# A change to a kernel

A Trainium2 kernel in raw Bass. Each change is traced through the code before it is run; then its result is given, and at the end why.

## The inputs

The reference program's inputs, by name, type and shape:

~~~text
x: float32 [4, 1024, 512]
ctx_768: float32 [4, 1024, 384]
L0_xattn_Wq: float32 [512, 1024]
L0_xattn_Wk: float32 [384, 1024]
L0_xattn_Wv: float32 [384, 1024]
L0_xattn_Wo: float32 [1024, 512]
L0_xattn_bo: float32 [512]
L0_xattn_gamma: float32 [512]
L0_xattn_beta: float32 [512]
L1_xattn_norm_w: float32 [512]
L1_xattn_wq: float32 [512, 512]
L1_xattn_wkv: float32 [384, 1024]
L1_xattn_wout: float32 [512, 512]
~~~

## The kernel

This version passes the check below. Parts that the changes do not touch are left out, as marked.

~~~python
from contextlib import ExitStack
import numpy as np
import concourse.bass as bass
from concourse import mybir
F32 = mybir.dt.float32
F32R = mybir.dt.float32r
F16 = mybir.dt.float16
ALU = mybir.AluOpType
ACT = mybir.ActivationFunctionType
AX = mybir.AxisListType
B, S, D, DC = 4, 1024, 512, 384
P = 128
TT = S // P
HALF = 512
HT = HALF // P
XC, CC = D // P, DC // P
HEADS = 16
D0, D1 = 64, D // HEADS
G0, G1 = P // D0, P // D1
TURNS0, TURNS1 = HEADS // G0, HEADS // G1
KT = S // P
LN_EPS = RMS_EPS = 1e-5
L2_EPS = 1e-12
QK_SCALE = 64.0
RING = 8
BANKS = 3
C_RING = 2
TURN = [(b, l, p) for b in range(B) for l in (0, 1) for p in range((TURNS0, TURNS1)[l])]
N_TURNS = len(TURN)
HEADS_OF = [(G0, G1)[l] for _, l, _ in TURN]
WIDTH_OF = [(D0, D1)[l] for _, l, _ in TURN]
UNITS_OF = [g // 2 for g in HEADS_OF]
ORDER = ((0, 0), (0, 1), (1, 0), (1, 1), (2, 0), (2, 1), (3, 0), (3, 1), (4, 0), (4, 1), (5, 0), (5, 1),
         (6, 0), (7, 0), (6, 1), (7, 1), (8, 0), (9, 0), (8, 1), (9, 1), (10, 0), (10, 1), (11, 0), (11, 1))
HALVES = [(b * (TURNS0 + TURNS1) + t, n) for b in range(B) for t, n in ORDER]
HALF_NO = {half: i + 1 for i, half in enumerate(HALVES)}
def first_turn(b, l):
    return TURN.index((b, l, 0))
class Entry:
    def __init__(self, kind, t, i=0):
        self.kind, self.t, self.i = kind, t, i
        self.full = self.act = self.dve = self.high = self.rope = None
        self.banks, self.before = (), ()
        self.cols = P
WORK = ("R", "T", "q", "k", "v", "kr", "qr", "kT", "qT", "den", "den_end", "out", "ct", "xt")
ACT_FREES = ("T", "v", "den", "ct", "xt")
HIGHS = ("q", "k", "kT", "qT")
def E(kind, t, *which):
    return [Entry(kind, t, i) for i in (which or (0,))]
def rowmaxes(t, half):
    return [Entry("R", t, (half, n, qt)) for n in range(2) for qt in range(HT)]
def transposed(l, b, half, *cs):
    return [Entry("xt", (b, l), (c, half)) for c in cs]
def context(b, *ts):
    s = []
    for t in ts:
        s += E("ct", b, t)
        if b > 0 and t + C_RING < TT:
            s += E("load_c", b, t + C_RING)
    return s
class Step:
    def __init__(self, t=None, n=None, kts=(), late=False):
        self.t, self.n, self.kts, self.late = t, n, kts, late
        self.first, self.early, self.fill, self.rest = [], [], [], []
def layer0_beside(b, p, n, t):
    nx, ah = t + 1, t + 2
    if p < 6:
        if n == 0:
            return [E("T", t, 1) + (E("k", nx, 1) if p == 0 and b > 0 else []), E("q", nx, 1), E("v", nx, 0), E("v", nx, 1)]
        return [E("T", nx, 0), E("q", ah, 0), E("k", ah, 0), E("k", ah, 1)]
    t6, t7, t8, t9 = (b * (TURNS0 + TURNS1) + i for i in (6, 7, 8, 9))
    return {(6, 0): [E("T", t6, 1), E("q", t7, 1), E("v", t7, 0), E("v", t7, 1) + E("T", t7, 0)],
            (7, 0): [[], E("kr", t8, 0), E("kr", t8, 1), []],
            (6, 1): [E("T", t7, 1), [], [], E("kT", t8, 0, 1) + E("norm_a", (b, 1), 0) + E("kr", t9, 0)],
            (7, 1): [E("norm_b", (b, 1), 0) + E("v", t8, 0) + transposed(1, b, 0, 0, 1, 2, 3) + E("qr", t8, 0),
                     E("v", t8, 1) + E("kr", t9, 1), E("qT", t8, 0), []]}[p, n]
def layer1_beside(b, p, n):
    t8, t9, t10, t11, t12, t13 = (b * (TURNS0 + TURNS1) + i for i in range(8, 14))
    s = {(0, 0): [E("qr", t9, 0), E("v", t9, 0), [], E("v", t9, 1), E("kT", t9, 0), E("kT", t9, 1),
                  E("qT", t9, 0) + E("norm_a", (b, 1), 1), E("norm_b", (b, 1), 1)],
         (1, 0): [transposed(1, b, 1, 0, 1), transposed(1, b, 1, 2, 3), E("qr", t8, 1), E("kr", t10, 0), [], E("qT", t8, 1),
                  E("qr", t9, 1), []],
         (0, 1): [E("kr", t10, 1), [], [], E("qT", t9, 1) + E("qr", t10, 0), [], [], E("qr", t10, 1), []],
         (1, 1): [E("v", t10, 0), [], E("v", t10, 1), E("kT", t10, 0, 1), E("kr", t11, 0), E("qT", t10, 0), [], []],
         (2, 0): [E("qT", t10, 1) + E("kr", t11, 1), E("v", t11, 0), [], E("v", t11, 1), E("qr", t11, 0), E("kT", t11, 0),
                  E("kT", t11, 1), []],
         (2, 1): [E("qr", t11, 1), [], [], E("qT", t11, 0), [], E("qT", t11, 1), [], []],
         (3, 0): [[] for _ in range(8)],
         (3, 1): [[] for _ in range(8)]}[p, n]
    more = ()
    if b < B - 1:
        more = {(1, 0): ((1, E("load_x", b + 1, 0, 1) + E("load_c", b + 1, *range(C_RING))),),
                (0, 1): ((4, E("norm_a", (b + 1, 0), 0)), (5, E("norm_b", (b + 1, 0), 0))),
                (1, 1): ((6, E("norm_a", (b + 1, 0), 1)), (7, E("norm_b", (b + 1, 0), 1))),
                (2, 0): ((4, context(b + 1, 0)), (5, context(b + 1, 1)), (6, context(b + 1, 2)), (7, context(b + 1, 3))),
                (2, 1): ((1, context(b + 1, 4)), (2, context(b + 1, 5)), (3, context(b + 1, 6)), (4, context(b + 1, 7)),
                         (6, transposed(0, b + 1, 0, 0, 1)), (7, transposed(0, b + 1, 0, 2, 3))),
                (3, 0): ((0, E("k", t12, 0)), (1, E("k", t12, 1)), (2, E("q", t12, 0)), (3, transposed(0, b + 1, 1, 0, 1)),
                         (4, transposed(0, b + 1, 1, 2, 3)), (6, E("q", t12, 1))),
                (3, 1): ((0, E("v", t12, 0)), (2, E("v", t12, 1)), (4, E("T", t12, 0)), (7, E("k", t13, 0) + E("q", t13, 0))),
                }.get((p, n), ())
    for at, entries in more:
        s[at] += entries
    return s
def maxima_beside(t, n):
    b, l, p = TURN[t]
    if l == 1:
        if p < TURNS1 - 1 or b == B - 1:
            return [[]] * 8
        r = rowmaxes(t + 1, 0) + rowmaxes(t + 1, 1)
        ends = (0, 0, 0, 0, 1, 2, 3, 4, 5, 6, 7, 8, 9, 10, 12, 14, 16)
        return [r[ends[8 * n + i]:ends[8 * n + i + 1]] for i in range(8)]
    for_turn, half = {(6, 0): (t + 1, 0), (7, 0): (t, 1)}.get((p, n), (t + 1, n))
    if p > 5 and n == 1:
        return [[]] * 4
    r = rowmaxes(for_turn, half)
    return [r[2 * i:2 * i + 2] for i in range(4)]
def add_results(half, t, n, beside):
    b, l, p = TURN[t]
    outs = [Entry("out", t, n * HT + i) for i in range(HT)]
    if len(half) == 8:
        beside[0] += E("den", t, n)
        half[2].early += E("recip", t, n)
        half[4].early += E("norm_o", t, n)
        each = 2 if (l, p) == (0, TURNS0 - 1) else 1
        for i in range(HT // each):
            beside[4 + i][:0] = outs[i * each:(i + 1) * each]
        if (l, p) == (1, TURNS1 - 1) and n == 0 and b < B - 1:
            beside[7] += E("swap", b + 1, 0)
        return
    beside[0][:0] = E("den", t, n)
    half[1].early += E("recip", t, n)
    half[2].early += E("norm_o", t, n)
    if l == 1:
        beside[2][:0] = outs[0:2]
        beside[3][:0] = outs[2:4] + E("swap", b + 1, 1)
    elif (p, n) == (7, 0):
        beside[2][:0] = outs[0:2]
        beside[3][:0] = outs[2:4]
    else:
        beside[2][:0] = outs[0:1]
        beside[3][:0] = outs[1:2]
def make_plan():
    first = Step()
    r = rowmaxes(0, 0) + rowmaxes(0, 1)
    for i, e in enumerate(r):
        e.banks = (BANKS + i % 2 * 2, BANKS + i % 2 * 2 + 1)
    first.fill = (context(0, 0, 1, 2, 3) + E("norm_a", (0, 0), 0) + E("norm_b", (0, 0), 0) + E("k", 0, 0)
                  + transposed(0, 0, 0, 0, 1, 2, 3) + E("q", 0, 0) + E("norm_a", (0, 0), 1) + context(0, 4, 5, 6, 7)
                  + E("k", 0, 1) + E("norm_b", (0, 0), 1))
# ... lines 151 to 154 left out
    first.late = True
    steps = [first]
    for j, (t, n) in enumerate(HALVES):
        b, l, p = TURN[t]
        n_steps = 8 if l else 4
        beside = layer1_beside(b, p, n) if l else layer0_beside(b, p, n, t)
        maxima = maxima_beside(t, n)
        per = KT // n_steps
        half = [Step(t, n, tuple(range(i * per, i * per + per))) for i in range(n_steps)]
        half[-1].late = (l, p, n) == (0, 6, 0)
        if j > 0:
            add_results(half, *HALVES[j - 1], beside)
        if j > 1 and TURN[HALVES[j - 1][0]][1] == 0:
            t0, n0 = HALVES[j - 2]
            if TURN[t0][1] == 0 and (TURN[t0][2], n0) != (7, 0):
                for i in range(2):
                    beside[i] = E("out", t0, n0 * HT + 2 + i) + beside[i]
        for i, st in enumerate(half):
            st.first, st.rest = maxima[i][:-1], maxima[i][-1:]
            st.fill = beside[i]
        if (l, p, n) == (0, 6, 0):
            st.fill = st.fill[:1] + st.rest + st.fill[1:]
            st.rest = []
        steps += half
    end = Step()
    t = N_TURNS - 1
    end.fill = E("den_end", t, 1) + E("norm_o", t, 1) + E("out", t, 4, 5, 6, 7)
# ... lines 182 to 188 left out
PLAN = make_plan()
def in_order(st):
    return st.first + st.early + st.fill + st.rest
def on_vector(st):
    at = max([n for n, e in enumerate(st.fill) if e.kind in WORK], default=0)
    if st.rest and st.fill and st.fill[at].kind in HIGHS:
        return st.first + st.early, st.fill[:at] + st.rest + st.fill[at:]
    return st.first + st.early, st.fill + st.rest
def number():
    items = {}
    last = [None] * (BANKS + 4)
    n = {"full": 0, "act": 0, "dve": 0, "high": 0, "rope": 0}
    for st in PLAN:
        lasts = [e for e in st.fill if e.kind in WORK][-1:]
        for e in in_order(st):
            items[e.kind, e.t, e.i] = e
            if st.t is not None:
                e.cols = WIDTH_OF[st.t]
            if e.kind not in WORK:
                continue
            if e.kind == "R":
                e.banks = e.banks or (0, 1)
            else:
                free = range(BANKS)
                if st.rest:
                    free = (2,) if e in lasts else (0, 1)
                e.banks = (min(free, key=lambda b: (last[b].full if last[b] else 0, b)),)
            e.before = list({last[b].full: last[b] for b in e.banks if last[b]}.values())
            n["full"] += 1
            e.full = n["full"]
            if e.kind in ACT_FREES:
                n["act"] += 1
                e.act = n["act"]
            if e.kind in HIGHS:
                n["high"] += 1
                e.high = n["high"]
            if e.kind in ("kr", "qr"):
                n["rope"] += 1
                e.rope = n["rope"]
            for b in e.banks:
                last[b] = e
        for part in on_vector(st):
            for e in part:
                if e.kind in WORK and e.kind not in ACT_FREES:
                    n["dve"] += 1
                    e.dve = n["dve"]
    return items
ITEM = number()
UNIT = [(t, n, kt, u) for t, n in HALVES for kt in range(KT) for u in range(UNITS_OF[t])]
UNIT_NO = {unit: i for i, unit in enumerate(UNIT)}
ADD_NO = {}
# ... lines 240 to 242 left out
def half_no(t, n):
    return HALF_NO[t, n]
def buffer_of(t, n):
    return HALF_NO[t, n] % 2
def block_no(t, n, kt):
    return (half_no(t, n) - 1) * KT + kt + 1
def adds_after(t, n, kt, u):
    return ADD_NO[t, n, max(kt, 1), u]
def turn0_no(t):
    b, _, p = TURN[t]
    return b * TURNS0 + p
def norm_no(which, half):
    b, l = which
    return 4 * b + 2 * l + half + 1
def build(nc, rows, x, ctx_in, wq0, wk0, wv0, wo0, bo, gamma, beta, norm_w, wq1, wkv1, wout1,
          cos_t, sin_t, ident_t, out):
    kv1 = wkv1.rearrange("(c p) n -> p c n", p=P)
    WEIGHTS = ({"q": wq0.rearrange("(c p) n -> p c n", p=P), "k": wk0.rearrange("(c p) n -> p c n", p=P),
# ... lines 261 to 265 left out
    out_rows = out.rearrange("b (t p) d -> b p t d", p=P)
    def tokens(half):
        return slice(half * HALF, (half + 1) * HALF)
    def tile(t):
        return slice(t * P, (t + 1) * P)
    def tiles_of(half):
        return slice(half * HT, (half + 1) * HT)
    with ExitStack() as ctx:
        def sb(name, shape, dt=F32, scope=ctx):
            return scope.enter_context(nc.sbuf_tensor(name, shape, dt))
        def sem(name):
            return ctx.enter_context(nc.semaphore(name))
# ... lines 278 to 294 left out
        hT = sb("hT", [P, XC, S])
        cT = sb("cT", [P, CC, S])
        wq = [sb(f"wq{i}", [P, XC, P]) for i in range(2)]
        wk = [sb(f"wk{i}", [P, CC, P]) for i in range(2)]
        wv = [sb(f"wv{i}", [P, CC, P]) for i in range(2)]
# ... lines 300 to 311 left out
        raw = [sb(f"raw_{n}", [P, TT, G1, D1]) for n in ("k", "q")]
        turned = [sb(f"turned{i}", [P, HT, G1, D1]) for i in range(2)]
        squares = [sb(f"squares{i}", [P, HT * G1, D1]) for i in range(2)]
        sumsq = [sb(f"sumsq{i}", [P, HT * G1]) for i in range(2)]
# ... lines 316 to 327 left out
        scores = ctx.enter_context(nc.psum_tensor("scores", [P, 4, HALF], F32))
        o_acc = ctx.enter_context(nc.psum_tensor("o_acc", [P, HALF], F32))
        work = ctx.enter_context(nc.psum_tensor("work", [P, BANKS, HALF], F32))
# ... lines 331 to 341 left out
        w_in = {(n, i): sem(f"w{n}_in{i}") for n in ("q", "k", "v", "o") for i in range(2)}
# ... lines 343 to 351 left out
        dve_freed = sem("dve_freed")
# ... lines 353 to 365 left out
        squares_ok = sem("squares_ok")
        sum_step = sem("sum_step")
        sumsq_ok = sem("sumsq_ok")
        turn_step = sem("turn_step")
        scaled_ok = sem("scaled_ok")
        block = ctx.enter_context(nc.Block())
        def unit_slot(t, n, kt, u):
            return UNIT_NO[t, n, kt, u] % RING
        def unit_banks(t, n, kt, u):
            first = 2 * (UNIT_NO[t, n, kt, u] % 2)
            return slice(first, first + 2)
        def wait_freed(eng, e):
            if e.act is not None:
                eng.wait_ge(act_freed, e.act)
            else:
                eng.wait_ge(dve_freed, e.dve)
        def context_tile(b, t):
            if b == 0:
                return first_c[:, t, :], c_in[t * C_RING // TT], 16
            return c_ring[:, t % C_RING, :], c_in[t % C_RING], 16 * ((b - 1) * TT // C_RING + t // C_RING + 2)
        def maxima_banks(e):
            return work[:, 0:2, :] if e.banks[0] < BANKS else scores[:, e.banks[0] - BANKS:e.banks[1] - BANKS + 1, :]
# ... lines 388 to 405 left out
            def load_weights(t, n):
                b, l, p = TURN[t]
                kinds = {"q": ("q", "qr"), "k": ("k", "kr"), "v": ("v",), "o": ("out",)}[n]
                if t >= 2:
                    sp.wait_ge(work_full, max(e.full for e in ITEM.values() if e.t == t - 2 and e.kind in kinds))
                if n == "o":
                    src, dst = WEIGHTS[l]["o"][p * P:(p + 1) * P, :], wo[t % 2][:, :]
                else:
                    src, dst = WEIGHTS[l][n][:, :, p * P:(p + 1) * P], {"q": wq, "k": wk, "v": wv}[n][t % 2][:, :, :]
                sp.dma_start(dst, src).then_inc(w_in[n, t % 2], 16)
            def load_x(b, half):
                if b > 0:
                    sp.wait_ge(work_full, ITEM["xt", (b - 1, 1), (XC - 1, half)].full)
                sp.dma_start(stage[:, tiles_of(half), :], x_rows[b, :, tiles_of(half), :]).then_inc(x_in[half], 16)
            def load_context(b, t):
                if t >= C_RING:
                    sp.wait_ge(work_full, ITEM["ct", b, t - C_RING].full)
                elif b > 1:
                    sp.wait_ge(work_full, ITEM["ct", b - 1, TT - C_RING + t].full)
                dst, done, _ = context_tile(b, t)
                sp.dma_start(dst, c_rows[b, :, t, :]).then_inc(done, 16)
            def load_resid(b, half):
                sp.dma_start(resid[:, tiles_of(half), :], x_rows[b, :, tiles_of(half), :]).then_inc(resid_in[half], 16)
            def store(b, half):
                sp.wait_ge(dve_freed, ITEM["out", first_turn(b, 1) + TURNS1 - 1, half * HT + HT - 1].dve)
                sp.dma_start(out_rows[b, :, tiles_of(half), :], resid[:, tiles_of(half), :]).then_inc(stored[half], 16)
            def send_sums(t, n):
                g, d, no = HEADS_OF[t], WIDTH_OF[t], half_no(t, n)
                sp.wait_ge(act_freed, ITEM["den", t, n].act)
                sp.dma_start(rows[0, 0:g, tokens(n)], sums[0:(g - 1) * d + 1:d, :]).then_inc(den_out, 16)
                sp.wait_ge(den_out, 16 * no)
                sp.wait_ge(recip_ok, no - 1)
                with nc.allow_non_contiguous_dma("runs of four sums"):
                    sp.dma_start(den_t[:, 0:g, :], rows[0, 0:g, tokens(n)].rearrange("h (p j) -> p h j", j=HT)).then_inc(den_in, 16)
            def send_recips(t, n):
                g, no = HEADS_OF[t], half_no(t, n)
                sp.wait_ge(recip_ok, no)
                with nc.allow_non_contiguous_dma("runs of four reciprocals"):
                    sp.dma_start(rows[1, 0:g, tokens(n)].rearrange("h (p j) -> p h j", j=HT), recip_t[:, 0:g, :]).then_inc(recip_out, 16)
                sp.wait_ge(recip_out, 16 * no)
                sp.wait_ge(o_norm_ok, no - 1)
                for h in range(G1):
                    row = h * g // G1
                    sp.dma_start(recip[h * D1:(h + 1) * D1, :], rows[1, row:row + 1, tokens(n)].to_broadcast([D1, HALF])).then_inc(recip_in, 16)
            def entry(e):
                if e.kind == "den":
                    send_sums(e.t, e.i)
                elif e.kind == "recip":
                    send_recips(e.t, e.i)
                elif e.kind in ("load_q", "load_k", "load_v", "load_o"):
                    load_weights(e.t, e.kind[-1])
                elif e.kind == "load_c":
                    load_context(e.t, e.i)
                elif e.kind == "load_x":
                    load_x(e.t, e.i)
                elif e.kind == "swap":
                    store(e.t - 1, e.i)
                    sp.wait_ge(stored[e.i], 16 * e.t)
                    load_resid(e.t, e.i)
# ... lines 465 to 490 left out
        def _(pe):
            def claim(e):
                for before in e.before:
                    wait_freed(pe, before)
            def columns(e):
                return [slice(c, c + e.cols) for c in range(0, P, e.cols)]
            def part(t, r):
                return slice(t * P + r.start, t * P + r.stop)
            def rowmax(e):
                half, n, qt = e.i
                claim(e)
                pe.wait_ge(high_ok, ITEM["k", e.t, n].high)
                pe.wait_ge(high_ok, ITEM["q", e.t, half].high)
                par = e.t % 2
                for h in range(G0):
                    r = slice(h * D0, (h + 1) * D0)
                    mm = pe.matmul(maxima_banks(e)[:, h, :], high[0, "q", par][r, tile(half * HT + qt)], high[0, "k", par][r, tokens(n)],
                                   start=True, stop=True)
                mm.then_inc(work_full, 1)
            def scored(t, n, kt):
                par, l = t % 2, TURN[t][1]
                if kt == 0:
                    if l == 0:
                        wait_freed(pe, ITEM["k", t, 0])
                        wait_freed(pe, ITEM["q", t, n])
                        wait_freed(pe, ITEM["T", t, n])
                    else:
                        wait_freed(pe, ITEM["kT", t, 0])
                        wait_freed(pe, ITEM["qT", t, n])
                if kt == KT // 2:
                    wait_freed(pe, ITEM["k" if l == 0 else "kT", t, 1])
                kh, kl, qh, ql = high[l, "k", par], low[l, "k", par], high[l, "q", par], low[l, "q", par]
                if (t, n, kt) == (0, 0, 0):
                    wait_freed(pe, ITEM["R", 0, (1, 1, HT - 1)])
                units = [UNIT_NO[t, n, kt, u] for u in range(UNITS_OF[t])]
                if units[-1] >= 2:
# ... lines 527 to 533 left out
                for i, (kk, qq) in enumerate(products):
                    for h in range(g):
# ... lines 536 to 538 left out
                        if i == len(products) - 1 and h % 2 == 1:
                            mm.then_inc(scores_ok, 1)
            def attend(t, n, kt):
                par, g, d = t % 2, HEADS_OF[t], WIDTH_OF[t]
                if kt == 0 and half_no(t, n) > 1:
                    pe.wait_ge(o_copied, half_no(t, n) - 1)
                if n == 0 and kt in (0, KT // 2):
                    wait_freed(pe, ITEM["v", t, 2 * kt // KT])
                pe.wait_ge(exp_ok, UNIT_NO[t, n, kt, UNITS_OF[t] - 1] + 1)
                for h in range(g):
                    mm = pe.matmul(o_acc[h * d:(h + 1) * d, :], v_tok[par][:, kt, h * d:(h + 1) * d],
                                   probs[:, unit_slot(t, n, kt, h // 2), h % 2, :], start=(kt == 0), stop=(kt == KT - 1))
                mm.then_inc(av_ok, 1)
            def entry(e):
                if e.kind not in WORK:
                    return
                claim(e)
                par = e.t % 2 if e.kind not in ("ct", "xt") else None
                w = work[:, e.banks[0], :]
                if e.kind in ("q", "k", "v", "qr", "kr"):
                    pe.wait_ge(w_in[e.kind[0], par], 16 * (e.t // 2 + 1))
                    b, l, p = TURN[e.t]
                    if p == 0:
                        if e.kind in ("k", "v"):
                            wait_freed(pe, ITEM["ct", b, HT * e.i + HT - 1])
                        elif e.kind in ("q", "qr"):
                            wait_freed(pe, ITEM["xt", (b, l), (XC - 1, e.i)])
                    wt = {"k": wk, "q": wq, "v": wv}[e.kind[0]][par]
                    src, n_c = (hT, XC) if e.kind[0] == "q" else (cT, CC)
                    if e.kind in ("q", "k"):
                        for c in range(n_c):
                            for r in columns(e):
                                mm = pe.matmul(w[r, :], wt[:, c, r], src[:, c, tokens(e.i)], start=(c == 0), stop=(c == n_c - 1))
                    else:
                        for j in range(HT):
                            for c in range(n_c):
                                for r in columns(e):
                                    mm = pe.matmul(w[r, tile(j)], src[:, c, part(HT * e.i + j, r)], wt[:, c, :], start=(c == 0), stop=(c == n_c - 1))
                elif e.kind == "T":
                    pe.wait_ge(neg_max_ok, 2 * turn0_no(e.t) + e.i + 1)
                    for j in range(HT):
                        for r in columns(e):
                            mm = pe.matmul(w[r, tile(j)], neg_max[:, j, r], ident[:, :], start=True, stop=True)
                elif e.kind in ("kT", "qT"):
                    which = "kq".index(e.kind[0])
                    pe.wait_ge(scaled_ok, ITEM[e.kind[0] + "r", e.t, e.i].rope)
                    for j in range(HT):
                        mm = pe.transpose(w[:, tile(j)], raw[which][:, HT * e.i + j, :, :].rearrange("p h d -> p (h d)"), ident[:, :])
                elif e.kind in ("den", "den_end"):
                    g, d = HEADS_OF[e.t], WIDTH_OF[e.t]
                    pe.wait_ge(add_ok, ADD_NO[e.t, e.i, KT - 1, UNITS_OF[e.t] - 1])
                    for h in range(g):
                        mm = pe.matmul(w[h * d:(h + 1) * d, :], ones[TURN[e.t][1]][:, 0:d], acc[buffer_of(e.t, e.i)][:, h, :], start=True, stop=True)
                elif e.kind == "out":
                    n = e.i // HT
                    if e.i % HT == 0:
                        pe.wait_ge(o_norm_ok, half_no(e.t, n))
                        pe.wait_ge(w_in["o", par], 16 * (e.t // 2 + 1))
                    for r in columns(e):
                        mm = pe.matmul(w[r, :], o_sum[buffer_of(e.t, n)][:, part(e.i % HT, r)], wo[par][:, :], start=True, stop=True)
                elif e.kind == "ct":
                    src, done, value = context_tile(e.t, e.i)
                    pe.wait_ge(done, value)
                    for c in range(CC):
                        mm = pe.transpose(w[:, tile(c)], src[:, tile(c)], ident[:, :])
                elif e.kind == "xt":
                    c, half = e.i
                    pe.wait_ge(xn_ok, norm_no(e.t, half))
                    for j in range(HT):
                        mm = pe.transpose(w[:, tile(j)], stage[:, HT * half + j, tile(c)], ident[:, :])
                mm.then_inc(work_full, 1)
            pe.wait_ge(ident_in, 16)
            pe.wait_ge(consts_ok, 1)
            run(rowmax, scored, attend, entry)
        @block.scalar
        def _(act):
            def scored(t, n, kt):
                for u in range(UNITS_OF[t]):
                    no = UNIT_NO[t, n, kt, u]
                    if no >= RING:
                        before = UNIT[no - RING]
                        act.wait_ge(av_ok, block_no(*before[:3]))
                        act.wait_ge(add_ok, adds_after(*before))
                    act.wait_ge(scores_ok, no + 1)
                    act.activation(probs[:, no % RING, :, :], scores[:, unit_banks(t, n, kt, u), :], ACT.Exp,
                                   scale=(1.0, float(D1) ** 0.5 / QK_SCALE ** 2)[TURN[t][1]]).then_inc(exp_ok, 1)
            def attended(t, n, kt):
                if kt == KT - 1:
                    act.wait_ge(av_ok, block_no(t, n, kt))
                    act.activation(o_sum[buffer_of(t, n)][:, :], o_acc[:, :], ACT.Copy).then_inc(o_copied, 1)
            def entry(e):
                if e.kind not in WORK or e.kind in ("out", "den_end"):
                    return
                w = work[:, e.banks[0], :]
                par = e.t % 2 if e.kind not in ("ct", "xt") else None
                if e.kind in HIGHS:
                    act.wait_ge(work_full, e.full)
                    act.activation(high[TURN[e.t][1], e.kind[0], par][:, tokens(e.i)], w, ACT.Copy).then_inc(high_ok, 1)
                elif e.kind == "T":
                    act.wait_ge(work_full, e.full)
                    act.activation(shift[par][:, tokens(e.i)], w, ACT.Copy).then_inc(act_freed, 1)
                elif e.kind == "v":
                    act.wait_ge(work_full, e.full)
                    act.activation(v_tok[par][:, tiles_of(e.i), :].rearrange("p t d -> p (t d)"), w, ACT.Copy).then_inc(act_freed, 1)
                elif e.kind in ("kr", "qr"):
                    if e.rope > 2:
                        act.wait_ge(sumsq_ok, e.rope - 2)
                    act.wait_ge(work_full, e.full)
                    act.activation(squares[e.rope % 2][:, :, :].rearrange("p a d -> p (a d)"), w, ACT.Square).then_inc(squares_ok, 1)
                elif e.kind == "den":
                    if half_no(e.t, e.i) > 1:
                        act.wait_ge(den_out, 16 * (half_no(e.t, e.i) - 1))
                    act.wait_ge(work_full, e.full)
                    act.activation(sums[:, :], w, ACT.Copy).then_inc(act_freed, 1)
                elif e.kind == "ct":
                    act.wait_ge(work_full, e.full)
                    act.activation(cT[:, :, tile(e.i)], w[:, 0:DC].rearrange("p (c j) -> p c j", j=P), ACT.Copy).then_inc(act_freed, 1)
                elif e.kind == "xt":
                    c, half = e.i
                    scale, bias = ((affine[:, 0, c:c + 1], affine[:, 1, c:c + 1]), (affine[:, 2, c:c + 1], 0.0))[e.t[1]]
                    act.wait_ge(work_full, e.full)
                    act.activation(hT[:, c, tokens(half)], w, ACT.Identity, scale=scale, bias=bias).then_inc(act_freed, 1)
# ... lines 661 to 663 left out
        def _(dve):
            def rowmax(e):
                half, n, qt = e.i
                if (n, qt) == (0, 0) and (e.t, half) != (0, 0):
                    dve.wait_ge(neg_max_ok, 2 * turn0_no(e.t) + half)
                dve.wait_ge(work_full, e.full)
                dve.tensor_reduce(tile_max[:, qt, :, n:n + 1], maxima_banks(e), AX.X, ALU.max, negate=True).then_inc(dve_freed, 1)
                if (n, qt) == (1, HT - 1):
                    dve.wait_ge(dve_freed, e.dve)
                    dve.tensor_reduce(neg_max[:, :, 0:D0 + 1:D0], tile_max[:, :, :, :], AX.X, ALU.min).then_inc(neg_max_ok, 1)
# ... lines 674 to 688 left out
            def normalize_sums(t, n):
                if (t, n) == HALVES[-1]:
                    dve.wait_ge(dve_freed, ITEM["den_end", t, n].dve)
                else:
                    dve.wait_ge(recip_in, 16 * G1 * half_no(t, n))
                dve.wait_ge(o_copied, half_no(t, n))
                o = o_sum[buffer_of(t, n)]
                dve.tensor_tensor(o[:, :], o[:, :], recip[:, :], ALU.mult).then_inc(o_norm_ok, 1)
            def row_stats(which, half):
                b, l = which
                no = norm_no(which, half)
# ... lines 700 to 702 left out
                else:
                    dve.wait_ge(dve_freed, ITEM["out", first_turn(b, 1) - 1, half * HT + HT - 1].dve)
                for t in range(half * HT, half * HT + HT):
                    v = dve.bn_stats(stats[:, t, :], src[:, t, :])
# ... lines 707 to 714 left out
                if l == 0:
                    dve.tensor_scalar(var_eps[:, ts], mv[:, ts, 1], LN_EPS, None, ALU.add).then_inc(var_ok, 1)
                else:
                    step = 2 * (2 * b + half)
                    dve.tensor_tensor(mean_sq[:, ts], mv[:, ts, 0], mv[:, ts, 0], ALU.mult).then_inc(mean_sq_step, 1)
                    dve.wait_ge(mean_sq_step, step + 1)
                    dve.tensor_tensor(mean_sq[:, ts], mean_sq[:, ts], mv[:, ts, 1], ALU.add).then_inc(mean_sq_step, 1)
                    dve.wait_ge(mean_sq_step, step + 2)
                    dve.tensor_scalar(var_eps[:, ts], mean_sq[:, ts], RMS_EPS, None, ALU.add).then_inc(var_ok, 1)
            def row_norm(which, half):
                b, l = which
                if l == 1:
                    dve.wait_ge(work_full, ITEM["xt", (b, 0), (XC - 1, half)].full)
                dve.wait_ge(rstd_ok, norm_no(which, half))
                for t in range(half * HT, half * HT + HT):
                    if l == 0:
                        v = dve.tensor_scalar(stage[:, t, :], stage[:, t, :], mv[:, t, 0:1], rstd[:, t:t + 1], ALU.subtract, ALU.mult)
                    else:
                        v = dve.tensor_scalar(stage[:, t, :], resid[:, t, :], rstd[:, t:t + 1], None, ALU.mult)
                v.then_inc(xn_ok, 1)
            def rotate(e, w):
# ... lines 736 to 738 left out
                c4 = cos[:, ts, :].unsqueeze(2).broadcast_to([P, HT, G1, D1])
                s4 = sin[:, ts, :].unsqueeze(2).broadcast_to([P, HT, G1, D1])
                dve.wait_ge(squares_ok, no)
                dve.tensor_tensor(raw[which][:, ts, :, :], w, c4, ALU.mult)
                if no > 2:
                    dve.wait_ge(scaled_ok, no - 2)
                dve.tensor_tensor(turned[no % 2][:, :, :, 0:mid], w[:, :, :, mid:D1], s4[:, :, :, 0:mid], ALU.mult)
                dve.tensor_tensor(turned[no % 2][:, :, :, mid:D1], w[:, :, :, 0:mid], s4[:, :, :, mid:D1], ALU.mult).then_inc(dve_freed, 1)
                dve.tensor_reduce(sumsq[no % 2][:, :], squares[no % 2][:, :, :], AX.X, ALU.add).then_inc(sum_step, 1)
                dve.wait_ge(sum_step, no)
                dve.tensor_scalar(sumsq[no % 2][:, :], sumsq[no % 2][:, :], L2_EPS ** 2, QK_SCALE ** -2, ALU.max, ALU.mult).then_inc(sumsq_ok, 1)
            def entry(e):
                w = work[:, e.banks[0], :] if e.banks and e.banks[0] < BANKS else None
                if e.kind in HIGHS:
                    l, n, par = TURN[e.t][1], e.kind[0], e.t % 2
                    hi = high[l, n, par][:, tokens(e.i)]
                    dve.wait_ge(work_full, e.full)
                    dve.wait_ge(high_ok, e.high)
                    dve.tensor_tensor(low[l, n, par][:, tokens(e.i)], w, hi.bitcast(F32) if l == 0 else hi, ALU.subtract).then_inc(dve_freed, 1)
                elif e.kind in ("kr", "qr"):
                    rotate(e, w)
                elif e.kind == "out":
                    n = e.i // HT
                    if e.i % HT == 0:
                        b, l, p = TURN[e.t]
                        if (l, p) == (0, 0):
                            dve.wait_ge(bias_ok, 2 * b + n + 1)
                    dve.wait_ge(work_full, e.full)
                    dve.tensor_tensor(resid[:, e.i, :], w, resid[:, e.i, :], ALU.add).then_inc(dve_freed, 1)
                elif e.kind == "den_end":
                    dve.wait_ge(work_full, e.full)
                    dve.reciprocal(recip[:, :], w).then_inc(dve_freed, 1)
                elif e.kind == "norm_o":
                    normalize_sums(e.t, e.i)
                elif e.kind == "recip":
                    g, no = HEADS_OF[e.t], half_no(e.t, e.i)
                    dve.wait_ge(den_in, 16 * no)
                    if no > 1:
                        dve.wait_ge(recip_out, 16 * (no - 1))
                    dve.reciprocal(recip_t[:, 0:g, :], den_t[:, 0:g, :]).then_inc(recip_ok, 1)
                elif e.kind == "norm_a":
                    row_stats(e.t, e.i)
                elif e.kind == "norm_b":
                    row_norm(e.t, e.i)
# ... lines 783 to 789 left out
        def _(pool):
            def finish_rotation(e):
                which, no, ts = "kq".index(e.kind[0]), e.rope, tiles_of(e.i)
                vec = raw[which][:, ts, :, :]
                pool.wait_ge(sumsq_ok, no)
                pool.tensor_tensor(inv[no % 2][:, :], sumsq[no % 2][:, :], power[:, :], ALU.pow).then_inc(turn_step, 1)
                pool.wait_ge(dve_freed, e.dve)
                pool.tensor_tensor(vec, vec, turned[no % 2][:, :, :, :], ALU.add).then_inc(turn_step, 1)
                pool.wait_ge(turn_step, 2 * no)
                vec = vec.rearrange("p t h d -> p (t h) d")
                pool.tensor_tensor(vec, vec, inv[no % 2][:, :].unsqueeze(2).broadcast_to([P, HT * G1, D1]), ALU.mult).then_inc(scaled_ok, 1)
            def add_bias(b, half):
                ts = tiles_of(half)
                if b == 0:
                    pool.wait_ge(xn_ok, norm_no((0, 0), 1))
                pool.wait_ge(resid_in[half], 16 * (b + 1))
                pool.tensor_tensor(resid[:, ts, :], resid[:, ts, :], bo_all[:, :].unsqueeze(1).broadcast_to([P, HT, D]), ALU.add).then_inc(bias_ok, 1)
            def entry(e):
                if e.kind in ("kr", "qr"):
                    finish_rotation(e)
                elif e.kind == "norm_a":
                    ts = tiles_of(e.i)
                    pool.wait_ge(var_ok, norm_no(e.t, e.i))
                    pool.tensor_tensor(rstd[:, ts], var_eps[:, ts], power[:, 0:HT], ALU.pow).then_inc(rstd_ok, 1)
                elif e.kind == "add_bias":
                    add_bias(e.t, e.i)
                elif e.kind == "swap":
                    add_bias(e.t, e.i)
# ... lines 818 to 821 left out
_INS = ['x', 'ctx_768', 'L0_xattn_Wq', 'L0_xattn_Wk', 'L0_xattn_Wv', 'L0_xattn_Wo', 'L0_xattn_bo', 'L0_xattn_gamma',
        'L0_xattn_beta', 'L1_xattn_norm_w', 'L1_xattn_wq', 'L1_xattn_wkv', 'L1_xattn_wout']
_OUTS = [((B, S, D), 'float32')]
def rope_tables():
    inv_freq = 1.0 / 10000.0 ** (np.arange(0, D1, 2, dtype=np.float32) / D1)
    freqs = np.einsum('i,j->ij', np.arange(S, dtype=np.float32), inv_freq)
    emb = np.concatenate([freqs, freqs], axis=-1)
    sign = np.where(np.arange(D1) < D1 // 2, -1.0, 1.0)
    return np.cos(emb).astype(np.float32), (np.sin(emb) * sign).astype(np.float32)
def kernel(**inputs):
# ... lines 832 to 840 left out
    for name, a in given.items():
        arrays[f"in_{name}_dram"] = a
        args.append(nc.dram_tensor(f"in_{name}_dram", a.shape, _mybir.dt.from_np(a.dtype), kind="ExternalInput").ap())
    for i, (shape, dtype) in enumerate(_OUTS):
        dt = _mybir.dt.from_np(_np.dtype(dtype))
        args.append(nc.dram_tensor(f"out_{i}_dram", shape, dt, kind="ExternalOutput").ap())
    rows = nc.dram_tensor("rows_dram", (2, G1, S), _mybir.dt.float32, kind="Internal").ap()
# ... lines 848 to 852 left out
~~~

## The check

Each version is built for the chip and then run in the instruction-level simulator with its race detector on. The run must end, and the outputs must be finite and agree with the reference within bounds. A version can fail by a data race, a semaphore race, a deadlock, NaN or inf, wrong values, a read of memory that it has not written, or a refusal by the build. The simulator fills memory that was never written with NaN and refuses most reads of bytes that still belong to an earlier tile.

## Change 1, to the kernel above

~~~diff
--- before.py
+++ after.py
@@ -41,12 +41,14 @@
         self.kind, self.t, self.i = kind, t, i
         self.full = self.act = self.dve = self.high = self.rope = None
         self.banks, self.before = (), ()
-        self.cols = P
+        self.cols, self.led = P, False
 WORK = ("R", "T", "q", "k", "v", "kr", "qr", "kT", "qT", "den", "den_end", "out", "ct", "xt")
 ACT_FREES = ("T", "v", "den", "ct", "xt")
 HIGHS = ("q", "k", "kT", "qT")
 def E(kind, t, *which):
     return [Entry(kind, t, i) for i in (which or (0,))]
+def lead(kind, t, i):
+    return [Entry("lead", t, (kind, i))]
 def rowmaxes(t, half):
     return [Entry("R", t, (half, n, qt)) for n in range(2) for qt in range(HT)]
 def transposed(l, b, half, *cs):
@@ -69,35 +71,38 @@
             return [E("T", t, 1) + (E("k", nx, 1) if p == 0 and b > 0 else []), E("q", nx, 1), E("v", nx, 0), E("v", nx, 1)]
         return [E("T", nx, 0), E("q", ah, 0), E("k", ah, 0), E("k", ah, 1)]
     t6, t7, t8, t9 = (b * (TURNS0 + TURNS1) + i for i in (6, 7, 8, 9))
-    return {(6, 0): [E("T", t6, 1), E("q", t7, 1), E("v", t7, 0), E("v", t7, 1) + E("T", t7, 0)],
+    return {(6, 0): [E("T", t6, 1), E("q", t7, 1), E("v", t7, 0) + E("T", t7, 0), E("v", t7, 1)],
             (7, 0): [[], E("kr", t8, 0), E("kr", t8, 1), []],
             (6, 1): [E("T", t7, 1), [], [], E("kT", t8, 0, 1) + E("norm_a", (b, 1), 0) + E("kr", t9, 0)],
-            (7, 1): [E("norm_b", (b, 1), 0) + E("v", t8, 0) + transposed(1, b, 0, 0, 1, 2, 3) + E("qr", t8, 0),
+            (7, 1): [E("norm_b", (b, 1), 0) + lead("v", t8, 0) + transposed(1, b, 0, 0, 1, 2, 3) + E("v", t8, 0) + E("qr", t8, 0),
                      E("v", t8, 1) + E("kr", t9, 1), E("qT", t8, 0), []]}[p, n]
 def layer1_beside(b, p, n):
     t8, t9, t10, t11, t12, t13 = (b * (TURNS0 + TURNS1) + i for i in range(8, 14))
-    s = {(0, 0): [E("qr", t9, 0), E("v", t9, 0), [], E("v", t9, 1), E("kT", t9, 0), E("kT", t9, 1),
-                  E("qT", t9, 0) + E("norm_a", (b, 1), 1), E("norm_b", (b, 1), 1)],
-         (1, 0): [transposed(1, b, 1, 0, 1), transposed(1, b, 1, 2, 3), E("qr", t8, 1), E("kr", t10, 0), [], E("qT", t8, 1),
-                  E("qr", t9, 1), []],
-         (0, 1): [E("kr", t10, 1), [], [], E("qT", t9, 1) + E("qr", t10, 0), [], [], E("qr", t10, 1), []],
-         (1, 1): [E("v", t10, 0), [], E("v", t10, 1), E("kT", t10, 0, 1), E("kr", t11, 0), E("qT", t10, 0), [], []],
-         (2, 0): [E("qT", t10, 1) + E("kr", t11, 1), E("v", t11, 0), [], E("v", t11, 1), E("qr", t11, 0), E("kT", t11, 0),
-                  E("kT", t11, 1), []],
-         (2, 1): [E("qr", t11, 1), [], [], E("qT", t11, 0), [], E("qT", t11, 1), [], []],
+    s = {(0, 0): [lead("qr", t9, 0), E("qr", t9, 0), lead("v", t9, 0), E("v", t9, 0) + E("kT", t9, 0), E("qT", t9, 0),
+                  E("kT", t9, 1) + E("norm_a", (b, 1), 1), lead("v", t9, 1) + E("norm_b", (b, 1), 1), E("v", t9, 1)],
+         (1, 0): [transposed(1, b, 1, 0, 1, 2, 3), lead("qr", t8, 1), E("qr", t8, 1), lead("kr", t10, 0), E("kr", t10, 0),
+                  E("qT", t8, 1), lead("qr", t9, 1), E("qr", t9, 1)],
+         (0, 1): [lead("kr", t10, 1), E("kr", t10, 1), lead("qr", t10, 0), E("qr", t10, 0), E("qT", t9, 1), lead("qr", t10, 1),
+                  E("qr", t10, 1), E("kT", t10, 0, 1)],
+         (1, 1): [lead("v", t10, 0), E("v", t10, 0) + E("qT", t10, 0), lead("kr", t11, 0) + E("qT", t10, 1), E("kr", t11, 0),
+                  lead("v", t10, 1), E("v", t10, 1), lead("kr", t11, 1), E("kr", t11, 1)],
+         (2, 0): [lead("qr", t11, 0), E("qr", t11, 0), lead("v", t11, 0) + E("kT", t11, 0), E("v", t11, 0) + E("kT", t11, 1),
+                  lead("qr", t11, 1), E("qT", t11, 0), E("qr", t11, 1), lead("v", t11, 1)],
+         (2, 1): [E("v", t11, 1), E("qT", t11, 1), [], [], [], [], [], []],
          (3, 0): [[] for _ in range(8)],
          (3, 1): [[] for _ in range(8)]}[p, n]
     more = ()
     if b < B - 1:
-        more = {(1, 0): ((1, E("load_x", b + 1, 0, 1) + E("load_c", b + 1, *range(C_RING))),),
-                (0, 1): ((4, E("norm_a", (b + 1, 0), 0)), (5, E("norm_b", (b + 1, 0), 0))),
-                (1, 1): ((6, E("norm_a", (b + 1, 0), 1)), (7, E("norm_b", (b + 1, 0), 1))),
-                (2, 0): ((4, context(b + 1, 0)), (5, context(b + 1, 1)), (6, context(b + 1, 2)), (7, context(b + 1, 3))),
-                (2, 1): ((1, context(b + 1, 4)), (2, context(b + 1, 5)), (3, context(b + 1, 6)), (4, context(b + 1, 7)),
-                         (6, transposed(0, b + 1, 0, 0, 1)), (7, transposed(0, b + 1, 0, 2, 3))),
-                (3, 0): ((0, E("k", t12, 0)), (1, E("k", t12, 1)), (2, E("q", t12, 0)), (3, transposed(0, b + 1, 1, 0, 1)),
-                         (4, transposed(0, b + 1, 1, 2, 3)), (6, E("q", t12, 1))),
-                (3, 1): ((0, E("v", t12, 0)), (2, E("v", t12, 1)), (4, E("T", t12, 0)), (7, E("k", t13, 0) + E("q", t13, 0))),
+        nb = b + 1
+        more = {(1, 0): ((1, E("load_x", nb, 0, 1) + E("load_c", nb, *range(C_RING))),),
+                (1, 1): ((5, E("norm_a", (nb, 0), 0)), (6, E("norm_b", (nb, 0), 0))),
+                (2, 1): ((0, E("norm_a", (nb, 0), 1)), (1, context(nb, 0, 1)), (2, context(nb, 2, 3) + transposed(0, nb, 0, 0, 1)),
+                         (2, E("norm_b", (nb, 0), 1)), (3, context(nb, 4, 5) + transposed(0, nb, 0, 2, 3)), (4, context(nb, 6, 7)),
+                         (5, transposed(0, nb, 1, 0, 1)), (6, transposed(0, nb, 1, 2, 3)), (7, lead("k", t12, 0))),
+                (3, 0): ((0, E("k", t12, 0)), (1, E("k", t12, 1)), (2, lead("q", t12, 0)), (3, E("q", t12, 0)), (4, lead("q", t12, 1)),
+                         (5, E("q", t12, 1))),
+                (3, 1): ((0, lead("v", t12, 0)), (1, E("v", t12, 0)), (2, lead("v", t12, 1)), (3, E("v", t12, 1)), (4, E("T", t12, 0)),
+                         (7, E("k", t13, 0) + E("q", t13, 0))),
                 }.get((p, n), ())
     for at, entries in more:
         s[at] += entries
@@ -108,18 +113,26 @@
         if p < TURNS1 - 1 or b == B - 1:
             return [[]] * 8
         r = rowmaxes(t + 1, 0) + rowmaxes(t + 1, 1)
-        ends = (0, 0, 0, 0, 1, 2, 3, 4, 5, 6, 7, 8, 9, 10, 12, 14, 16)
+        ends = (0, 0, 0, 0, 0, 0, 0, 2, 4, 6, 8, 10, 12, 14, 16, 16, 16)
         return [r[ends[8 * n + i]:ends[8 * n + i + 1]] for i in range(8)]
-    for_turn, half = {(6, 0): (t + 1, 0), (7, 0): (t, 1)}.get((p, n), (t + 1, n))
     if p > 5 and n == 1:
         return [[]] * 4
-    r = rowmaxes(for_turn, half)
-    return [r[2 * i:2 * i + 2] for i in range(4)]
-def add_results(half, t, n, beside):
+    if (p, n) == (5, 1):
+        r = rowmaxes(t + 1, 1) + rowmaxes(t + 2, 0)[:1]
+        ends = (0, 2, 5, 7, 9)
+    elif (p, n) == (6, 0):
+        r = rowmaxes(t + 1, 0)[1:]
+        ends = (0, 2, 5, 7, 7)
+    else:
+        r = rowmaxes(t, 1) if p == 7 else rowmaxes(t + 1, n)
+        ends = (0, 2, 4, 6, 8)
+    return [r[ends[i]:ends[i + 1]] for i in range(4)]
+def add_results(half, t, n, beside, maxima):
     b, l, p = TURN[t]
     outs = [Entry("out", t, n * HT + i) for i in range(HT)]
     if len(half) == 8:
-        beside[0] += E("den", t, n)
+        at = 0 if maxima[0] else len(beside[0])
+        beside[0][at:at] = E("den", t, n)
         half[2].early += E("recip", t, n)
         half[4].early += E("norm_o", t, n)
         each = 2 if (l, p) == (0, TURNS0 - 1) else 1
@@ -161,20 +174,24 @@
         maxima = maxima_beside(t, n)
         per = KT // n_steps
         half = [Step(t, n, tuple(range(i * per, i * per + per))) for i in range(n_steps)]
-        half[-1].late = (l, p, n) == (0, 6, 0)
         if j > 0:
-            add_results(half, *HALVES[j - 1], beside)
+            add_results(half, *HALVES[j - 1], beside, maxima)
         if j > 1 and TURN[HALVES[j - 1][0]][1] == 0:
             t0, n0 = HALVES[j - 2]
             if TURN[t0][1] == 0 and (TURN[t0][2], n0) != (7, 0):
                 for i in range(2):
                     beside[i] = E("out", t0, n0 * HT + 2 + i) + beside[i]
+        if (l, p, n) in ((0, 5, 1), (0, 6, 0)):
+            beside[2] += beside[1][:1]
+            beside[1] = maxima[1][1:2] + beside[1][1:]
+            maxima[1] = maxima[1][::2]
+        if (l, p, n) == (0, 6, 0):
+            beside[2] = maxima[2][1:] + beside[2][1:] + beside[2][:1]
+            maxima[2] = maxima[2][:1]
         for i, st in enumerate(half):
-            st.first, st.rest = maxima[i][:-1], maxima[i][-1:]
+            at = 1 if len(maxima[i]) == 1 and not (l == 1 or (p, n) == (7, 1)) else len(maxima[i]) - 1
+            st.first, st.rest = maxima[i][:at], maxima[i][at:]
             st.fill = beside[i]
-        if (l, p, n) == (0, 6, 0):
-            st.fill = st.fill[:1] + st.rest + st.fill[1:]
-            st.rest = []
         steps += half
     end = Step()
     t = N_TURNS - 1
@@ -195,25 +212,37 @@
         return st.first + st.early, st.fill[:at] + st.rest + st.fill[at:]
     return st.first + st.early, st.fill + st.rest
 def number():
-    items = {}
+    items = {(e.kind, e.t, e.i): e for st in PLAN for e in in_order(st)}
     last = [None] * (BANKS + 4)
     n = {"full": 0, "act": 0, "dve": 0, "high": 0, "rope": 0}
     for st in PLAN:
-        lasts = [e for e in st.fill if e.kind in WORK][-1:]
+        lasts = [e for e in st.fill if e.kind in WORK + ("lead",) and e.kind != "R"][-1:]
         for e in in_order(st):
-            items[e.kind, e.t, e.i] = e
+            at_end = e in lasts
             if st.t is not None:
                 e.cols = WIDTH_OF[st.t]
+            led = e.kind == "lead"
+            if led:
+                e = items[e.i[0], e.t, e.i[1]]
+                e.led = True
             if e.kind not in WORK:
                 continue
-            if e.kind == "R":
+            if e.led and not led:
+                pass
+            elif e.kind == "R":
                 e.banks = e.banks or (0, 1)
             else:
                 free = range(BANKS)
                 if st.rest:
-                    free = (2,) if e in lasts else (0, 1)
+                    free = (2,) if at_end else (0, 1)
+                free = [b for b in free if last[b] is None or last[b].full is not None]
                 e.banks = (min(free, key=lambda b: (last[b].full if last[b] else 0, b)),)
-            e.before = list({last[b].full: last[b] for b in e.banks if last[b]}.values())
+            if led or not e.led:
+                e.before = list({last[b].full: last[b] for b in e.banks if last[b]}.values())
+                for b in e.banks:
+                    last[b] = e
+            if led:
+                continue
             n["full"] += 1
             e.full = n["full"]
             if e.kind in ACT_FREES:
@@ -225,8 +254,6 @@
             if e.kind in ("kr", "qr"):
                 n["rope"] += 1
                 e.rope = n["rope"]
-            for b in e.banks:
-                last[b] = e
         for part in on_vector(st):
             for e in part:
                 if e.kind in WORK and e.kind not in ACT_FREES:
@@ -549,31 +576,44 @@
                     mm = pe.matmul(o_acc[h * d:(h + 1) * d, :], v_tok[par][:, kt, h * d:(h + 1) * d],
                                    probs[:, unit_slot(t, n, kt, h // 2), h % 2, :], start=(kt == 0), stop=(kt == KT - 1))
                 mm.then_inc(av_ok, 1)
+            def project(e, parts):
+                w = work[:, e.banks[0], :]
+                par = e.t % 2
+                pe.wait_ge(w_in[e.kind[0], par], 16 * (e.t // 2 + 1))
+                b, l, p = TURN[e.t]
+                if p == 0:
+                    if e.kind in ("k", "v"):
+                        wait_freed(pe, ITEM["ct", b, HT * e.i + HT - 1])
+                    elif e.kind in ("q", "qr"):
+                        wait_freed(pe, ITEM["xt", (b, l), (XC - 1, e.i)])
+                wt = {"k": wk, "q": wq, "v": wv}[e.kind[0]][par]
+                src, n_c = (hT, XC) if e.kind[0] == "q" else (cT, CC)
+                if e.kind in ("q", "k"):
+                    lo, hi = ((0, n_c), (0, n_c // 2), (n_c // 2, n_c))[parts]
+                    for c in range(lo, hi):
+                        for r in columns(e):
+                            mm = pe.matmul(w[r, :], wt[:, c, r], src[:, c, tokens(e.i)], start=(c == 0), stop=(c == n_c - 1))
+                else:
+                    lo, hi = ((0, HT), (0, HT // 2), (HT // 2, HT))[parts]
+                    for j in range(lo, hi):
+                        for c in range(n_c):
+                            for r in columns(e):
+                                mm = pe.matmul(w[r, tile(j)], src[:, c, part(HT * e.i + j, r)], wt[:, c, :], start=(c == 0), stop=(c == n_c - 1))
+                return mm
             def entry(e):
+                if e.kind == "lead":
+                    e = ITEM[e.i[0], e.t, e.i[1]]
+                    claim(e)
+                    project(e, 1)
+                    return
                 if e.kind not in WORK:
                     return
-                claim(e)
+                if not e.led:
+                    claim(e)
                 par = e.t % 2 if e.kind not in ("ct", "xt") else None
                 w = work[:, e.banks[0], :]
                 if e.kind in ("q", "k", "v", "qr", "kr"):
-                    pe.wait_ge(w_in[e.kind[0], par], 16 * (e.t // 2 + 1))
-                    b, l, p = TURN[e.t]
-                    if p == 0:
-                        if e.kind in ("k", "v"):
-                            wait_freed(pe, ITEM["ct", b, HT * e.i + HT - 1])
-                        elif e.kind in ("q", "qr"):
-                            wait_freed(pe, ITEM["xt", (b, l), (XC - 1, e.i)])
-                    wt = {"k": wk, "q": wq, "v": wv}[e.kind[0]][par]
-                    src, n_c = (hT, XC) if e.kind[0] == "q" else (cT, CC)
-                    if e.kind in ("q", "k"):
-                        for c in range(n_c):
-                            for r in columns(e):
-                                mm = pe.matmul(w[r, :], wt[:, c, r], src[:, c, tokens(e.i)], start=(c == 0), stop=(c == n_c - 1))
-                    else:
-                        for j in range(HT):
-                            for c in range(n_c):
-                                for r in columns(e):
-                                    mm = pe.matmul(w[r, tile(j)], src[:, c, part(HT * e.i + j, r)], wt[:, c, :], start=(c == 0), stop=(c == n_c - 1))
+                    mm = project(e, 2 if e.led else 0)
                 elif e.kind == "T":
                     pe.wait_ge(neg_max_ok, 2 * turn0_no(e.t) + e.i + 1)
                     for j in range(HT):
@@ -739,14 +779,14 @@
                 c4 = cos[:, ts, :].unsqueeze(2).broadcast_to([P, HT, G1, D1])
                 s4 = sin[:, ts, :].unsqueeze(2).broadcast_to([P, HT, G1, D1])
                 dve.wait_ge(squares_ok, no)
+                dve.tensor_reduce(sumsq[no % 2][:, :], squares[no % 2][:, :, :], AX.X, ALU.add).then_inc(sum_step, 1)
+                dve.wait_ge(sum_step, no)
+                dve.tensor_scalar(sumsq[no % 2][:, :], sumsq[no % 2][:, :], L2_EPS ** 2, QK_SCALE ** -2, ALU.max, ALU.mult).then_inc(sumsq_ok, 1)
                 dve.tensor_tensor(raw[which][:, ts, :, :], w, c4, ALU.mult)
                 if no > 2:
                     dve.wait_ge(scaled_ok, no - 2)
                 dve.tensor_tensor(turned[no % 2][:, :, :, 0:mid], w[:, :, :, mid:D1], s4[:, :, :, 0:mid], ALU.mult)
                 dve.tensor_tensor(turned[no % 2][:, :, :, mid:D1], w[:, :, :, 0:mid], s4[:, :, :, mid:D1], ALU.mult).then_inc(dve_freed, 1)
-                dve.tensor_reduce(sumsq[no % 2][:, :], squares[no % 2][:, :, :], AX.X, ALU.add).then_inc(sum_step, 1)
-                dve.wait_ge(sum_step, no)
-                dve.tensor_scalar(sumsq[no % 2][:, :], sumsq[no % 2][:, :], L2_EPS ** 2, QK_SCALE ** -2, ALU.max, ALU.mult).then_inc(sumsq_ok, 1)
             def entry(e):
                 w = work[:, e.banks[0], :] if e.banks and e.banks[0] < BANKS else None
                 if e.kind in HIGHS:
~~~

### Trace

1. Hunks in order.
- `Entry` gains `led`, and `lead(kind, t, i)` makes a placeholder entry.
- `layer0_beside` and `layer1_beside` move `T`, `v`, `kr`, `qr`, `kT`, `qT`, `norm_*`, `context` and `transposed`, and split some projections.
- `maxima_beside`, `add_results` and the loop in `make_plan` redistribute row maxima over work banks 0 and 1, and drop `late` for (0, 6, 0).
- `number` gives a led item its bank and `before` at the lead.
- `project` issues the first or second half of a projection; `entry` on PE uses it.
- `rotate` moves the reduce of `squares` and the scaling of `sumsq` ahead of the `raw` and `turned` products. It touches `sumsq[no % 2]`, `sum_step`, `sumsq_ok` and `scaled_ok`.

2. Bank ownership across a lead. Can another item take the bank of a half-done projection? `last[b] = e` is set at the lead with `e.full` still None, and `free = [b for b in free if last[b] is None or last[b].full is not None]` excludes it. In (7,1) step 0 there are no maxima: `v` t8 holds one bank, four `xt` use the other two, then `v` finishes. Row maxima ignore `free` and always take (0, 1). In (3,1) step 0 the maxima are two, `at` is 0, so the fill is `den`, `lead v`. The lead is `lasts`, `st.rest` is non-empty, and it gets bank 2. The same holds for the lead at step 2. In (3,0) the second `q` lead is at step 4 and its end at step 5, before the first maxima at step 6. No overlap follows.

3. Accumulation. For `q`/`k`, the lead does c from 0 to n_c // 2 with `start=(c == 0)`, and the second part goes on with `start` false. For XC = 4 that is 0,1 then 2,3; for CC = 3 it is 0 then 1,2. The Trainium skill's PSUM page confines a first-matmul clear to its own bank and quadrants, and nothing else writes that bank between. For `v`, `kr`, `qr` the split is by `j`, 0,1 then 2,3, so no group is cut open. `work_full` rises once, in the second part. `e.cols` comes from the item at build time for both parts.

4. Row maxima at (5,1). `ends` (0,2,5,7,9) puts nine entries in. Step 1 becomes r2 first, r3 in the fill, r4 rest, in order. r8 is (t7, half 0, n 0, qt 0) in step 3; it needs `q` t7 0 and `k` t7 0, issued by step 2. Its DVE wait is 2·7+0 = 14, and r7 closes t6 half 1 as increment 14 in batch 0. Satisfied.

5. At (6,0) step 2 the fill is r6, `v`, `T` t7 0, then two outs. Does `T` wait on a maximum issued later? r6 precedes it on PE and DVE, so `neg_max_ok` 15 can arrive. `T` t6 1 was at step 0, so `neg_max` is read before r6's final reduce. No cycle here.

6. Batch crossing. The last `v` of t11 is (2,1) step 1's predecessor, step 0; `context(nb, 0, 1)` starts at step 1, so `cT` is overwritten only after PE passed it. The last `qr` is (2,0) step 6 and the new `hT` starts at (2,1) step 2. `load_x` waits for the last `xt` of its half, now in (1,0) step 0. `T` t12 0 at (3,1) step 4 precedes r15 at step 5. These hold.

7. Single `raw` buffers. `kT` t9 0 in (0,0) step 3 comes before `kr` t10 0 in (1,0) step 4; `qT` t9 1 in (0,1) step 4 before `qr` t10 1 in step 6; `kT` t10 in (0,1) step 7 before `kr` t11 in (1,1). DVE waits on `squares_ok`, behind ACT's `work_full` wait, behind PE's in-order completion, so the transposes have read `raw` before it is overwritten.

8. `rotate` now. The new order is `dve.wait_ge(squares_ok, no)`, then `dve.tensor_reduce(sumsq[no % 2]...`, then the scaling, then `raw`, and only then `dve.wait_ge(scaled_ok, no - 2)`. Who still reads `sumsq[no % 2]`? Pool, in `pool.tensor_tensor(inv[no % 2][:, :], sumsq[no % 2][:, :], power[:, :], ALU.pow)` of rotation no − 2. Before the change, `scaled_ok` no − 2 was waited for before the reduce, and it comes after that pow. Is there another path?

9. Batch 0 numbers. `kr` t8 0 is 1, `kr` t8 1 is 2, `kr` t9 0 in (6,1) step 3 is 3, `qr` t8 0 in (7,1) step 0 is 4, `kr` t9 1 in (7,1) step 1 is 5. For 3, `kT` t8 0 and 1 sit just before on PE and wait `scaled_ok` 1 and 2, so rotation 3 is ordered with pow 1, and rotation 4 with pow 2.

10. Rotation 5 writes `sumsq[1]`, which pow 3 reads. DVE has waited only `scaled_ok` 2, at rotation 4. `squares_ok` 5 leads to ACT, whose wait is `sumsq_ok` 3: a DVE increment, made before pow 3 starts. It leads on to PE, where the last `scaled_ok` wait was 2; `qT` t8 0, which waits for 4, is in (7,1) step 2, after rotation 5's projection.

11. Other Pool signals: `rstd_ok` for (b, 1) half 0 comes from `norm_a`, placed before `kr` t9 0 in the plan, so it says nothing of pow 3. `bias_ok` is waited for only at turn (0, 0) outs. `turn_step` is waited for only by Pool. Bank claims lead to ACT and DVE counters. Nothing printed orders Pool's read of `sumsq[1]` with DVE's reduce. The left-out first lines of `rotate` are not judged.

12. Does the wait further down help? It stands after the reduce and the in-place scaling, so it orders only `turned`. `squares` stays guarded by ACT's wait on `sumsq_ok`; `inv` is Pool's own, with Pool's wait on `turn_step` unchanged.

13. Weighing. Leads, banks and maxima hold on the printed lines; SP's load placement is partly in left-out lines. The removed protection in `rotate` leaves an unordered write after read on `sumsq[1]` between DVE and Pool at rotation 5. A Pool delay would give wrong scales, though in usual timing the values would come out right. With the race detector on, the forecast is a data race.

Verdict before the run: it fails with a data race (chance of passing: 10 in 100).

### Result

The version failed with a data race.

~~~text
RaceCondition: Single-core race (core 0)
WRITE(sumsq1) without proper synchronization with prior op READ(sumsq1) which is Pool instruction #18, but this WRITE is only synchronized with Pool instructions through #17.
Prior Instruction I-40610 :  PL TensorTensor wait:S[sumsq_ok]>=3 out=[dt.float32@inv1_set:[[16, 128], [1, 16]]] in=[dt.float32@sumsq1_set:[[16, 128], [1, 16]], dt.float32@power_set:[[16, 128], [1, 16]]] op=AluOpType.pow  update:S[turn_step]++1
Current Instruction I-34964 : DVE TensorReduce wait:S[squares_ok]>=5 out=[dt.float32@sumsq1_set:[[16, 128], [1, 16]]] in=[dt.float32@squares1_set:[[512, 128], [32, 16], [1, 32]]] op=AluOpType.add axis=AxisListType.X  update:S[sum_step]++1
~~~

## Trying a fix

Step 10 of the trace found this fault: DVE's reduce with `squares_ok` 5 overwrites `sumsq1` while Pool #18, the pow with `sumsq_ok` 3, may still read it. DVE must wait for `scaled_ok` `no - 2` before the reduce, as it did before the change.

~~~diff
--- before.py
+++ after.py
@@ -780,10 +780,10 @@
                 s4 = sin[:, ts, :].unsqueeze(2).broadcast_to([P, HT, G1, D1])
                 dve.wait_ge(squares_ok, no)
+                if no > 2:
+                    dve.wait_ge(scaled_ok, no - 2)
                 dve.tensor_reduce(sumsq[no % 2][:, :], squares[no % 2][:, :, :], AX.X, ALU.add).then_inc(sum_step, 1)
                 dve.wait_ge(sum_step, no)
                 dve.tensor_scalar(sumsq[no % 2][:, :], sumsq[no % 2][:, :], L2_EPS ** 2, QK_SCALE ** -2, ALU.max, ALU.mult).then_inc(sumsq_ok, 1)
                 dve.tensor_tensor(raw[which][:, ts, :, :], w, c4, ALU.mult)
-                if no > 2:
-                    dve.wait_ge(scaled_ok, no - 2)
                 dve.tensor_tensor(turned[no % 2][:, :, :, 0:mid], w[:, :, :, mid:D1], s4[:, :, :, 0:mid], ALU.mult)
                 dve.tensor_tensor(turned[no % 2][:, :, :, mid:D1], w[:, :, :, 0:mid], s4[:, :, :, mid:D1], ALU.mult).then_inc(dve_freed, 1)
~~~

The multiplication that raises `scaled_ok` waits for `turn_step` 2·no, which counts the pow, so the moved wait orders every reduce after the pow two rotations earlier. It still precedes both `turned` writes, and Pool needs only earlier DVE work to raise it, so no cycle arises. The reduce and scaling stay ahead of the products. The remaining risk is a second fault in the moved plan entries that this race hid. Chance of passing: 83 in 100.

The patched version passed the check.

The run confirms that the moved wait closes the race; the patched version was not run on a chip. It cures the fault and keeps the sums ahead of the products, but the `raw` product now waits too. "DVE must wait for `scaled_ok`" is too strict: `turn_step` 2 * (no - 2) would also cover the pow. "Pool needs only earlier DVE work" is false: its queue holds `pool.wait_ge(resid_in[half], 16 * (b + 1))`, a DMA's count.

## Why change 1 failed

The deciding rule is in the message: a write needs synchronization with the prior read. The Trainium skill's architecture page says that engines run independently and that unsynced concurrent access to the same memory is a real hazard. Before the change the `scaled_ok` wait stood ahead of the reduce and protected `sumsq` along with `turned`. ACT's wait on `sumsq_ok` protects `squares` alone. A chip could take rotation 5's sums into rotation 3's scale if Pool lagged (not run).

The trace in hindsight. The forecast was right. Step 10 decided it, on the numbering of step 9. Two side remarks are too wide. Step 2 says that row maxima always take banks (0, 1), but `make_plan` gives those of the first step banks of `scores`; no lead stands in the printed part of that step. Step 6 puts the last `xt` that `load_x` waits for in (1,0) step 0, which holds for half 1 alone; that of half 0 is in (7,1) step 0 of layer 0. The forecast rests on neither. Step 11 left the first lines of `rotate` unjudged; the message settles that no wait in them orders pow 3 before rotation 5's reduce. SP's load placement, left open in step 13, and the leads, banks and maxima of steps 2 to 7 stand unchanged in the patched version, so the check found no fault in them.

To carry over. When a write to a buffer that another engine reads is moved up within an engine's program, check whether it crosses the wait that shows the other engine's last read is complete, and whether another path still orders the two; a semaphore that only allowed that read to start does not order it.
